# A change to a kernel

A Trainium2 kernel in raw Bass for eight cores. Each change is traced through the code before it is run; then its result is given, and at the end why.

## The inputs

From the reference program:

~~~python
kernel_name = 'mk_adj_preln_d2_adj_r2_4b2689'
~~~

The reference program's inputs, by name, type and shape, before any split over the cores:

~~~text
x: float32 [4096, 128]
adj: float32 [4096, 4096]
L0_gnn_kernel: float32 [128, 128]
L0_gnn_bias: float32 [128]
L0_gnn_beta: float32 [4096]
L1_gnn_W_msg: float32 [128, 128]
L1_gnn_b_msg: float32 [128]
L1_gnn_W_q: float32 [128, 128]
L1_gnn_W_k: float32 [128, 128]
L1_gnn_gate_bias: float32 []
L1_gnn_W_upd: float32 [256, 128]
L1_gnn_b_upd: float32 [128]
L1_gnn_ln_gamma: float32 [128]
L1_gnn_ln_beta: float32 [128]
~~~

## The kernel

This version passes the check below. Parts that the changes do not touch are left out, as marked.

~~~python
import concourse.bass as bass
from concourse import mybir
from contextlib import ExitStack
CORES = 8
P = 128
N = 4096
F = 128
W = N // CORES
BLOCKS = N // W
CHUNKS = N // P
QUAD = W // P
QUADS = CHUNKS // QUAD
PAIR = 2
UNITS = CHUNKS // PAIR
RING = 5
TILE_RING = 5
LN_EPS = 1e-5
NATIVE = {0: range(UNITS), 1: (0,)}
LO_ON_VECTOR_GATED = (0, 3, 7, 11)
LO_ON_VECTOR = (3, 7, 11)
GROUP_START = [0, 4, 8, 12, 16, 24]
GROUP_SIZE = [4, 4, 4, 4, 8, 8]
GROUPS = len(GROUP_SIZE)
GROUP_MAX = max(GROUP_SIZE)
X_AFTER_QUAD = {0: (1, 2), 1: (3,), 2: (4,), 3: (5,)}
ROWS_AFTER_QUAD = 1
WEIGHTS_AFTER_QUAD = 9
GATED_FROM = 2
IN_STREAM = 6
F32 = mybir.dt.float32
F32R = mybir.dt.float32r
ALU = mybir.AluOpType
ACT = mybir.ActivationFunctionType
X_STATS_AT = {1: 3, 3: 4, 5: 5}
X_SHIFT_AT = {1: 2, 2: 3, 4: 4, 6: 5}
PE_G, ACT_G_HI, DVE_G_LO = 3, 7, 11
WARM_UP = 16
(PE_PROJECT, PE_TURN, PE_MESSAGE, PE_MSG_TURN, PE_OWN, PE_QUERY) = 1, 9, 11, 13, 14, 17
(ACT_SUMS, ACT_DEG, ACT_RELU, ACT_TURNED, ACT_MSG, ACT_MSG_OUT, ACT_OWN, ACT_Q_HI) = 3, 1, 11, 14, 16, 18, 19, 21
(DVE_DEG, DVE_RESIDUAL, DVE_SHIFT, DVE_MSGT_LO, DVE_Q_LO) = 1, 5, 7, 17, 20
POOL_RSTD = 7
DVE_OWN = 15
ACT_LOAD = 3
ACT_SQUARE = 7
PE_LOGITS = (3, 9)
ACT_SIGMOID = (8, 14)
DVE_GATE = (9, 14)
AGGREGATE = (11, 14)
FIRST_LATER = 1
def native(b, k):
    return k in NATIVE.get(b, ())
def epilogues(b, k):
    return [(e, k + (b - 1 - e) * UNITS) for e in (b - 2, b - 1) if e >= 0]
def gated(b):
    return b - GATED_FROM if GATED_FROM <= b < GATED_FROM + IN_STREAM else None
def gate_stage(b, k, places):
    x = gated(b)
    return [(x, pr) for pr in range(2)
            if x is not None and k == min(places[pr] + (FIRST_LATER if x == 0 else 0), UNITS - 1)]
SPLIT = [(b, k) for b in range(BLOCKS) for k in range(UNITS) if not native(b, k)]
NATIVES = [(b, k) for b in range(BLOCKS) for k in range(UNITS) if native(b, k)]
LO_VECTOR = [(b, k) for b, k in SPLIT if k in (LO_ON_VECTOR if gated(b) is None else LO_ON_VECTOR_GATED)]
LO_POOL = [u for u in SPLIT if u not in LO_VECTOR]
DEG_OPS = UNITS - 1
def gnn_kernel(nc, x, adj_t, weights, rows, cols, out):
    ctx = ExitStack()
    with ctx:
        def sb(name, shape, dt=F32):
            return ctx.enter_context(nc.sbuf_tensor(name, shape, dt))
        def pb(name, shape):
            return ctx.enter_context(nc.psum_tensor(name, shape, F32))
        def sem(name):
            return ctx.enter_context(nc.semaphore(name))
        adj = sb("adj", [P, RING, QUAD, W])
# ... lines 75 to 80 left out
        msg = sb("msg", [P, CHUNKS, F])
        msgt_hi = sb("msgt_hi", [P, N], F32R)
        msgt_lo = sb("msgt_lo", [P, N], F32R)
        q_hi = sb("q_hi", [P, W], F32R)
# ... lines 85 to 87 left out
        agg_sb = sb("agg_sb", [P, W])
        node_a = sb("node_a", [P, QUAD, F])
        node_b = sb("node_b", [P, W])
        msgt_f = sb("msgt_f", [P, W])
        w_sb = sb("w_sb", [P, 6, F])
        W0, WMSG, WU_H, WU_A, WQ_T, WK_T = (w_sb[:, k, :] for k in range(6))
        rows_sb = sb("rows_sb", [P, 4 * F + 1])
        BIAS0, B_UPD, GAMMA, BETA_LN = (rows_sb[:, k * F:(k + 1) * F] for k in range(4))
        GATE_BIAS = rows_sb[:, 4 * F:4 * F + 1]
        cols_sb = sb("cols_sb", [P, CHUNKS + 1])
        B_MSG = cols_sb[:, CHUNKS:CHUNKS + 1]
        g_hi = sb("g_hi", [P, F], F32R)
        g_lo = sb("g_lo", [P, F], F32R)
        ident = sb("ident", [P, P])
        ones = sb("ones", [P, 1])
        minus_half = sb("minus_half", [P, GROUP_MAX])
        eps = sb("eps", [P, GROUP_MAX])
        stats_sb = sb("stats_sb", [P, QUAD, 6])
        mean_var_sb = sb("mean_var_sb", [P, QUAD, 2])
        ve_sb = sb("ve_sb", [P, 3, QUAD])
        inv_deg = sb("inv_deg", [P, QUAD])
        LN_BLOCK = (stats_sb[:, :, :], mean_var_sb[:, :, :], ve_sb[:, 0, :], ve_sb[:, 1, :], ve_sb[:, 2, :])
        def ln_group(g):
            n = GROUP_SIZE[g]
            room = agg_sb[:, 11 * GROUP_START[g]:11 * (GROUP_START[g] + n)]
            return (room[:, 0:6 * n].rearrange("p (k s) -> p k s", s=6),
                    room[:, 6 * n:8 * n].rearrange("p (k s) -> p k s", s=2),
                    room[:, 8 * n:9 * n], room[:, 9 * n:10 * n], room[:, 10 * n:11 * n])
        agg_ps = pb("agg_ps", [P, 2, W])
# ... lines 117 to 119 left out
        scr = pb("scr", [P, W])
# ... lines 121 to 123 left out
        cols_landed = sem("cols_landed")
        adj_landed = [sem(f"adj_landed{r}") for r in range(RING)]
        gate_adj_landed = sem("gate_adj_landed")
        consts_ready = sem("consts_ready")
        ident_zeroed = sem("ident_zeroed")
        ident_ready = sem("ident_ready")
        bn_done = sem("bn_done")
        stats_ready = sem("stats_ready")
        eps_added = sem("eps_added")
        rstd_ready = sem("rstd_ready")
        shift_ready = sem("shift_ready")
        h_ready = sem("h_ready")
        h_hi_ready = sem("h_hi_ready")
        h_lo_ready = sem("h_lo_ready")
        bias_added = sem("bias_added")
        g_ready = sem("g_ready")
        g_hi_ready = sem("g_hi_ready")
        g_lo_ready = sem("g_lo_ready")
        diagonal_set = sem("diagonal_set")
        deg_added = sem("deg_added")
        deg_copied = sem("deg_copied")
        deg_done = sem("deg_done")
        last_degrees_ready = sem("last_degrees_ready")
        native_used = sem("native_used")
# ... lines 148 to 154 left out
        inv_ready = sem("inv_ready")
# ... lines 156 to 159 left out
        msgt_ready = sem("msgt_ready")
        msgt_copied = sem("msgt_copied")
        msgt_split = sem("msgt_split")
        msg_turned = sem("msg_turned")
        msg_ready = sem("msg_ready")
        own_updated = sem("own_updated")
# ... lines 166 to 181 left out
        def sub(ap, e):
            return ap[:, e * P:(e + 1) * P]
        def nodes(ap, b):
            return ap[:, b * QUAD:(b + 1) * QUAD, :]
        def block_cols(ap, b):
            return ap[:, b * W:(b + 1) * W]
        def by_chunk(ap):
            return ap.rearrange("p (a f) -> p a f", a=QUAD)
        def adj_unit(b, k):
            return adj[:, (b * QUADS + k // 2) % RING, k % 2 * PAIR:(k % 2 + 1) * PAIR, :]
        def gate_tile(x):
            if x < IN_STREAM:
                return gate_adj[:, :, :]
            return adj[:, (BLOCKS * QUADS + x - IN_STREAM) % RING, :, :]
        def gate_pair(x, pr):
            return gate_tile(x)[:, pr * PAIR:(pr + 1) * PAIR, :]
        def logits_of(m):
            return deg_ps if m >= 2 * IN_STREAM and m % 2 else logit_ps
        def half_cols(ap, half):
            return ap[:, half * W // 2:(half + 1) * W // 2]
        def half_nodes(ap, b, half):
            return ap[:, b * QUAD + half * PAIR:b * QUAD + (half + 1) * PAIR, :]
        def last_projected_half(half):
            return scr[:, 0:W // 2] if half == 0 else agg_ps[:, 1, 0:W // 2]
        def last_half(half):
            return agg_ps[:, half, 0:W // 2]
        def ln_half(half):
            pair = slice(half * PAIR, (half + 1) * PAIR)
            return (stats_sb[:, pair, :], mean_var_sb[:, pair, :], ve_sb[:, 0, pair], ve_sb[:, 1, pair],
                    ve_sb[:, 2, pair])
        def landed(eng, d):
            eng.wait_ge(adj_landed[d % RING], 16 * (d // RING + 1))
        def gate_tile_landed(eng, x):
            if x < IN_STREAM:
                eng.wait_ge(gate_adj_landed, 16 * (x + 1))
            else:
                landed(eng, BLOCKS * QUADS + x - IN_STREAM)
        def adj_ready(eng, b, k):
            landed(eng, b * QUADS + k // 2)
            if k // 2 == b:
                eng.wait_ge(diagonal_set, b + 1)
        def wait_lo(eng, unit):
            if unit in LO_POOL:
                eng.wait_ge(lo_pool_ready, LO_POOL.index(unit) + 1)
            else:
                eng.wait_ge(lo_vector_ready, LO_VECTOR.index(unit) + 1)
        def tile_slot(unit):
            return SPLIT.index(unit) % TILE_RING
        def tile_free(eng, unit):
            before = SPLIT.index(unit) - TILE_RING
            if before >= 0:
                eng.wait_ge(split_used, before + 1)
        def group_of(c):
            return max(g for g in range(GROUPS) if GROUP_START[g] <= c)
        def group_cols(ap, g):
            return ap[:, GROUP_START[g]:GROUP_START[g] + GROUP_SIZE[g], :]
        LAST = BLOCKS - 1
        LN_FIRST = GROUPS
        LN_END = LN_FIRST + BLOCKS + 1
        block = ctx.enter_context(nc.Block())
        @block.sync
        def _(sp):
            def tile_done(d):
                b, q = d // QUADS, d % QUADS
                for k in (2 * q, 2 * q + 1):
                    if native(b, k):
                        sp.wait_ge(native_used, NATIVES.index((b, k)) + 1)
                    else:
                        wait_lo(sp, (b, k))
                sp.wait_ge(deg_added, b * DEG_OPS + 2 * q + 1)
            def load(d, b, q):
                if d >= RING:
                    tile_done(d - RING)
                sp.dma_start(adj[:, d % RING, :, :], adj_t[b, q]).then_inc(adj_landed[d % RING], 16)
            def load_x(g):
                sp.dma_start(group_cols(x1, g), group_cols(x, g)).then_inc(x_landed[g], 16)
            load_x(0)
            for d in range(BLOCKS * QUADS):
                load(d, d // QUADS, d % QUADS)
                for g in X_AFTER_QUAD.get(d, ()):
                    load_x(g)
                if d == ROWS_AFTER_QUAD:
                    sp.dma_start(rows_sb[:, :], rows.partition_broadcast(P)).then_inc(rows_landed, 16)
                if d == WEIGHTS_AFTER_QUAD:
                    sp.dma_start(w_sb[:, :, :], weights).then_inc(w_landed, 16)
            for x_tail in range(IN_STREAM, BLOCKS):
                load(BLOCKS * QUADS + x_tail - IN_STREAM, 0, x_tail)
            for half in range(2):
                sp.wait_ge(out_ready, half + 1)
                sp.dma_start(half_cols(out, half), half_nodes(node_a, 0, half).rearrange("p a f -> p (a f)")).then_inc(
                    out_stored, 16)
            sp.wait_ge(out_stored, 32)
        @block.tensor
        def _(pe):
            def split_products(dst, w_hi, w_lo, m_hi, m_lo, start, stop, before_lo=None):
                pe.matmul(dst, w_hi, m_hi, start=start, stop=False)
                pe.matmul(dst, w_lo, m_hi, start=False, stop=False)
                if before_lo is not None:
                    before_lo()
                return pe.matmul(dst, w_hi, m_lo, start=False, stop=stop)
            def neighbour_sums(b, k):
                dst = agg_ps[:, b % 2, :]
                if k == 0 and b >= 2:
                    pe.wait_ge(msg_ready, b - 1)
                unit = (b, k)
                for i in range(PAIR):
                    c = k * PAIR + i
                    start, stop = c == 0, c == CHUNKS - 1
                    if native(b, k):
                        if i == 0:
                            adj_ready(pe, b, k)
                            pe.wait_ge(h_ready, group_of(c) + 1)
                        mm = pe.matmul(dst, msg[:, c, :], adj_unit(b, k)[:, i, :], start=start, stop=stop)
                    else:
                        if i == 0:
                            if b == 1:
                                pe.wait_ge(h_lo_ready, group_of(c) + 1)
                            pe.wait_ge(hi_ready, SPLIT.index(unit) + 1)
                        s = tile_slot(unit)
                        mm = split_products(dst, h_hi[:, c, :], h_lo[:, c, :], tile_hi[:, s, i, :], tile_lo[:, s, i, :],
                                            start, stop, (lambda: wait_lo(pe, unit)) if i == 0 else None)
                mm.then_inc(native_used if native(b, k) else split_used, 1)
            def project(e):
                spare = agg_ps[:, e % 2, :]
                pe.wait_ge(sums_copied, e + 1)
                pe.wait_ge(deg_done, e + 1)
                if e == 0:
                    pe.wait_ge(w_landed, 16)
                else:
                    pe.wait_ge(msgt_copied, 2 * e)
                for a in range(QUAD):
                    pe.matmul(spare[:, a:a + 1], sub(deg_sb, a), ones[:, 0:1], start=True, stop=True)
                for a in range(QUAD):
                    mm = pe.matmul(sub(scr, a), sub(agg_sb, a), W0, start=True, stop=True)
                mm.then_inc(projected, 1)
            def turn(e):
                pe.wait_ge(h2_ready, e + 1)
                for a in range(QUAD):
                    mm = pe.transpose(sub(agg_ps[:, e % 2, :], a), node_a[:, a, :], ident[:, :])
                mm.then_inc(h2_turned, 1)
            def message(e):
                pe.wait_ge(h2t_ready, e + 1)
                pe.matmul(scr[:, :], WMSG, node_b[:, :], start=True, stop=True).then_inc(msgt_ready, 1)
# ... lines 325 to 329 left out
            def own_update():
                pe.wait_ge(h2t_ready, 1)
                for a in range(QUAD):
                    mm = pe.matmul(sub(logit_ps[:, 1, :], a), sub(node_b, a), WU_H, start=True, stop=True)
                mm.then_inc(own_updated, 1)
            def query():
                pe.wait_ge(g_lo_ready, 1)
                pe.wait_ge(msgt_split, 1)
                split_products(logit_ps[:, 0, :], g_hi[:, :], g_lo[:, :], block_cols(msgt_hi, 0),
                               block_cols(msgt_lo, 0), True, True).then_inc(q_ready, 1)
# ... lines 340 to 356 left out
            def aggregate(x, pr, parts=(0, 1)):
# ... lines 358 to 363 left out
                if parts[-1] == PAIR - 1:
                    mm.then_inc(pair_used, 1)
            def last_degrees():
                pe.wait_ge(deg_done, BLOCKS)
                pe.wait_ge(msg_ready, LAST)
                for a in range(QUAD):
                    mm = pe.matmul(agg_ps[:, 0, a:a + 1], sub(deg_sb, a), ones[:, 0:1], start=True, stop=True)
                mm.then_inc(last_degrees_ready, 1)
            def last_project(half):
                pe.wait_ge(sums_copied, BLOCKS + half)
                if half == 0:
                    pe.wait_ge(msgt_copied, 2 * LAST)
                else:
                    pe.wait_ge(sums_copied, BLOCKS + 1)
                for i in range(PAIR):
                    mm = pe.matmul(sub(last_projected_half(half), i), sub(agg_sb, half * PAIR + i), W0, start=True,
                                   stop=True)
                mm.then_inc(projected, 1)
            def last_turn(half):
                pe.wait_ge(h2_ready, BLOCKS + half)
                for i in range(PAIR):
                    mm = pe.transpose(sub(last_half(half), i), node_a[:, half * PAIR + i, :], ident[:, :])
                mm.then_inc(h2_turned, 1)
            def last_message(half):
                pe.wait_ge(h2t_ready, BLOCKS + half)
                pe.matmul(last_half(half), WMSG, half_cols(node_b, half), start=True,
                          stop=True).then_inc(msgt_ready, 1)
# ... lines 391 to 395 left out
            def epilogue(e, k):
                if k == PE_PROJECT:
                    project(e)
                if k == PE_TURN:
                    turn(e)
                if k == PE_MESSAGE:
                    message(e)
                if k == PE_MSG_TURN:
                    message_turn(e)
                if k == PE_OWN and e == 0:
                    own_update()
                if k == PE_QUERY and e == 0:
                    query()
            pe.wait_ge(consts_ready, 3)
            pe.wait_ge(ident_ready, 1)
            for _ in range(WARM_UP):
                pe.matmul(scr[:, 0:P], ident[:, :], ident[:, :], start=True, stop=True)
            for b in range(BLOCKS):
                for k in range(UNITS):
                    neighbour_sums(b, k)
                    if b == 1 and k == PE_G:
                        pe.matmul(logit_ps[:, 0, 0:F], WQ_T, WK_T, start=True, stop=True).then_inc(g_ready, 1)
                    for e, place in epilogues(b, k):
                        epilogue(e, place)
# ... lines 420 to 449 left out
        def _(act):
# ... lines 451 to 455 left out
            def h_group(g):
                _, _, _, rstd, shift = ln_group(g)
                act.wait_ge(shift_ready, g + 1)
                for n in range(GROUP_SIZE[g]):
                    c = GROUP_START[g] + n
                    i = act.activation(msg[:, c, :], x1[:, c, :], ACT.Relu, bias=shift[:, n:n + 1],
                                       scale=rstd[:, n:n + 1])
                i.then_inc(h_ready, 1)
            def h_part_hi(g):
                act.wait_ge(h_ready, g + 1)
                act.activation(group_cols(h_hi, g), group_cols(msg, g), ACT.Copy).then_inc(h_hi_ready, 1)
            def adj_hi(b, k):
                unit = (b, k)
                if native(b, k):
                    return
                adj_ready(act, b, k)
                tile_free(act, unit)
                act.activation(tile_hi[:, tile_slot(unit), :, :], adj_unit(b, k), ACT.Copy).then_inc(hi_ready, 1)
            def copy_degrees(e):
                act.wait_ge(deg_added, (e + 1) * DEG_OPS)
                if e:
                    act.wait_ge(projected, e)
                act.activation(deg_sb[:, :], deg_ps[:, 0, :], ACT.Copy).then_inc(deg_copied, 1)
            def copy_sums(e):
                last = (e, UNITS - 1)
                if native(*last):
                    act.wait_ge(native_used, NATIVES.index(last) + 1)
                else:
                    act.wait_ge(split_used, SPLIT.index(last) + 1)
                if e:
                    act.wait_ge(projected, e)
                act.activation(agg_sb[:, :], agg_ps[:, e % 2, :], ACT.Copy).then_inc(sums_copied, 1)
            def relu(e):
                act.wait_ge(shift_ready, LN_FIRST + e + 1)
                if e:
                    act.wait_ge(h2_turned, e)
# ... lines 492 to 495 left out
            def turned(e):
                act.wait_ge(h2_turned, e + 1)
                if e:
                    act.wait_ge(msgt_ready, e)
                if e == 1:
                    act.wait_ge(own_updated, 1)
                act.activation(node_b[:, :], agg_ps[:, e % 2, :], ACT.Copy).then_inc(h2t_ready, 1)
            def message_copy(e):
                act.wait_ge(msgt_ready, e + 1)
                if e:
                    act.wait_ge(msg_turned, e)
                    act.wait_ge(msgt_split, e)
                act.activation(msgt_f[:, :], scr[:, :], ACT.Identity, bias=B_MSG).then_inc(msgt_copied, 1)
                act.activation(block_cols(msgt_hi, e), scr[:, :], ACT.Identity, bias=B_MSG).then_inc(msgt_copied, 1)
            def message_out(e):
                act.wait_ge(msg_turned, e + 1)
                if e == 0:
                    act.wait_ge(h_lo_ready, GROUPS)
                    act.wait_ge(native_used, len(NATIVES))
                act.activation(nodes(msg, e), by_chunk(agg_ps[:, e % 2, :]), ACT.Copy).then_inc(msg_ready, 1)
            def own_copy():
                act.wait_ge(own_updated, 1)
                act.activation(u1[:, :, :], by_chunk(logit_ps[:, 1, :]), ACT.Copy).then_inc(own_copied, 1)
            def query_hi():
                act.wait_ge(q_ready, 1)
                act.activation(q_hi[:, :], logit_ps[:, 0, :], ACT.Copy).then_inc(q_hi_ready, 1)
            def square(x):
                gate_tile_landed(act, x)
                act.activation(gate_tile(x), gate_tile(x), ACT.Square).then_inc(squared, 1)
# ... lines 525 to 529 left out
            def epilogue(e, k):
                if k == ACT_DEG:
                    copy_degrees(e)
                if k == ACT_SUMS:
                    copy_sums(e)
                if k == ACT_RELU:
                    relu(e)
                if k == ACT_TURNED:
                    turned(e)
                if k == ACT_MSG:
                    message_copy(e)
                if k == ACT_MSG_OUT:
                    message_out(e)
                if k == ACT_OWN and e == 0:
                    own_copy()
                if k == ACT_Q_HI and e == 0:
                    query_hi()
            for g in range(GROUPS):
                h_group(g)
                if g:
                    h_part_hi(g - 1)
            h_part_hi(GROUPS - 1)
            act.wait_ge(rows_landed, 16)
            act.wait_ge(cols_landed, 16)
            for b in range(BLOCKS):
                for k in range(UNITS):
                    adj_hi(b, k)
                    for e, place in epilogues(b, k):
                        epilogue(e, place)
                    if k == ACT_LOAD and gated(b) is not None:
                        load_gate_adj(gated(b))
                    if b == 1 and k == ACT_G_HI:
                        act.wait_ge(g_ready, 1)
                        act.activation(g_hi[:, :], logit_ps[:, 0, 0:F], ACT.Copy).then_inc(g_hi_ready, 1)
                    if gated(b) is not None and k == ACT_SQUARE:
                        square(gated(b))
# ... lines 566 to 570 left out
            message_out(LAST - 1)
            square(LAST)
            act.wait_ge(split_used, len(SPLIT))
            act.wait_ge(projected, LAST)
            for half in range(2):
                act.activation(half_cols(agg_sb, half), half_cols(agg_ps[:, 1, :], half), ACT.Copy).then_inc(
                    sums_copied, 1)
            act.wait_ge(h2_turned, LAST)
            for half in range(2):
                if half == 0:
                    sigmoid(LAST - 1, 0)
                act.wait_ge(shift_ready, LN_FIRST + BLOCKS + half)
                for i in range(PAIR):
                    a = half * PAIR + i
# ... lines 585 to 611 left out
        def _(dve):
            dve.memset(ones[:, :], 1.0).then_inc(consts_ready, 1)
            dve.memset(minus_half[:, :], -0.5).then_inc(consts_ready, 1)
            dve.memset(eps[:, :], LN_EPS).then_inc(consts_ready, 1)
            def layer_stats(parts, n, ln):
                for k, part in enumerate(parts):
                    i = dve.bn_stats(ln[0][:, k, :], part)
                i.then_inc(bn_done, 1)
                dve.wait_ge(bn_done, n + 1)
                for k in range(len(parts)):
                    i = dve.bn_aggr(ln[1][:, k, :], ln[0][:, k, :])
                i.then_inc(stats_ready, 1)
            def layer_shift(n, ln):
                dve.wait_ge(rstd_ready, n + 1)
                dve.scalar_tensor_tensor(out=ln[4], in0=ln[1][:, :, 0], scalar=-1.0, in1=ln[3], op0=ALU.mult,
                                         op1=ALU.mult).then_inc(shift_ready, 1)
            def x_stats(g):
                dve.wait_ge(x_landed[g], 16)
                layer_stats([x1[:, GROUP_START[g] + n, :] for n in range(GROUP_SIZE[g])], g, ln_group(g))
            def set_diagonal(b):
                landed(dve, b * QUADS + b)
                for a in range(QUAD):
                    at = sub(adj[:, (b * QUADS + b) % RING, a, :], a)
                    c = b * QUAD + a
                    i = dve.scalar_tensor_tensor(out=at, in0=ident[:, :], scalar=cols_sb[:, c:c + 1], in1=at,
                                                 op0=ALU.mult, op1=ALU.add)
                i.then_inc(diagonal_set, 1)
            def add_degrees(b, k):
                if k == 0:
                    return
                if k == 1 or k % 2 == 0:
                    adj_ready(dve, b, k)
                here = adj_unit(b, k)
                if k == 1:
                    if b:
                        dve.wait_ge(deg_done, b)
                    dve.tensor_tensor(deg_ps[:, :, :], adj_unit(b, 0), here, ALU.add).then_inc(deg_added, 1)
                    return
                dve.wait_ge(deg_added, b * DEG_OPS + k - 1)
                dve.tensor_tensor(deg_ps[:, :, :], deg_ps[:, :, :], here, ALU.add).then_inc(deg_added, 1)
            def finish_degrees(b):
                dve.wait_ge(deg_copied, b + 1)
                dve.tensor_tensor(deg_sb[:, :], deg_ps[:, 1, :], deg_sb[:, :], ALU.add).then_inc(deg_done, 1)
            def part_lo(b, k):
                unit = (b, k)
                dve.wait_ge(hi_ready, SPLIT.index(unit) + 1)
                s = tile_slot(unit)
                dve.tensor_tensor(tile_lo[:, s, :, :], adj_unit(b, k), tile_hi[:, s, :, :].bitcast(F32),
                                  ALU.subtract).then_inc(lo_vector_ready, 1)
            def residual(e):
                dve.wait_ge(projected, e + 1)
                dve.reciprocal(inv_deg[:, :], agg_ps[:, e % 2, 0:QUAD]).then_inc(inv_ready, 1)
                dve.wait_ge(inv_ready, e + 1)
                dve.wait_ge(bias_added, group_of(e * QUAD) + 1)
                for a in range(QUAD):
                    c = e * QUAD + a
                    i = dve.scalar_tensor_tensor(out=x1[:, c, :], in0=sub(scr, a), scalar=inv_deg[:, a:a + 1],
                                                 in1=x1[:, c, :], op0=ALU.mult, op1=ALU.add)
                i.then_inc(x1_ready, 1)
                dve.wait_ge(x1_ready, e + 1)
                if e:
                    dve.wait_ge(h2_ready, e)
                layer_stats([x1[:, e * QUAD + a, :] for a in range(QUAD)], LN_FIRST + e, LN_BLOCK)
            def message_t_lo(e):
                dve.wait_ge(msgt_copied, 2 * (e + 1))
                dve.tensor_tensor(block_cols(msgt_lo, e), msgt_f[:, :], block_cols(msgt_hi, e).bitcast(F32),
                                  ALU.subtract).then_inc(msgt_split, 1)
            def own_terms():
                dve.wait_ge(own_copied, 1)
                dve.tensor_tensor(u1[:, :, :], u1[:, :, :], B_UPD.unsqueeze(1).broadcast_to([P, QUAD, F]),
                                  ALU.add).then_inc(u1_ready, 1)
                dve.wait_ge(h2_ready, 1)
                dve.tensor_tensor(nodes(x1, 0), nodes(x1, 0), BETA_LN.unsqueeze(1).broadcast_to([P, QUAD, F]),
                                  ALU.add).then_inc(beta_added, 1)
            def query_lo():
                dve.wait_ge(q_hi_ready, 1)
                dve.tensor_tensor(q_lo[:, :], logit_ps[:, 0, :], q_hi[:, :].bitcast(F32),
                                  ALU.subtract).then_inc(q_lo_ready, 1)
            def gates(x, pr):
                m = 2 * x + pr
                dve.wait_ge(squared, x + 1)
                dve.wait_ge(sig_ready, m + 1)
                dve.tensor_tensor(gate_pair(x, pr), gate_pair(x, pr), logits_of(m)[:, :, :],
                                  ALU.mult).then_inc(gate_ready, 1)
            def epilogue(e, k):
                if k == DVE_RESIDUAL:
                    residual(e)
                if k == DVE_SHIFT:
                    layer_shift(LN_FIRST + e, LN_BLOCK)
                if k == DVE_MSGT_LO:
                    message_t_lo(e)
                if k == DVE_Q_LO and e == 0:
                    query_lo()
            x_stats(0)
            layer_shift(0, ln_group(0))
            dve.wait_ge(cols_landed, 16)
            dve.wait_ge(ident_ready, 1)
            set_diagonal(0)
            x_stats(1)
            x_stats(2)
            layer_shift(1, ln_group(1))
            for b in range(BLOCKS):
                for k in range(UNITS):
                    if (b, k) in LO_VECTOR:
                        part_lo(b, k)
                    if b and k == max(2 * b - 2, 1):
                        set_diagonal(b)
                    if b and k == DVE_DEG:
                        finish_degrees(b - 1)
                    add_degrees(b, k)
                    if b == 0 and k in X_STATS_AT:
                        x_stats(X_STATS_AT[k])
                    if b == 0 and k in X_SHIFT_AT:
                        layer_shift(X_SHIFT_AT[k], ln_group(X_SHIFT_AT[k]))
                    if b == 1 and k == DVE_G_LO:
                        dve.wait_ge(g_hi_ready, 1)
                        dve.tensor_tensor(g_lo[:, :], logit_ps[:, 0, 0:F], g_hi[:, :].bitcast(F32),
                                          ALU.subtract).then_inc(g_lo_ready, 1)
                        dve.wait_ge(rows_landed, 16)
                    for e, place in epilogues(b, k):
# ... lines 732 to 736 left out
            message_t_lo(LAST - 1)
            finish_degrees(LAST)
            dve.wait_ge(last_degrees_ready, 1)
            dve.reciprocal(inv_deg[:, :], agg_ps[:, 0, 0:QUAD]).then_inc(inv_ready, 1)
            dve.wait_ge(inv_ready, BLOCKS)
            dve.wait_ge(bias_added, GROUPS)
            dve.wait_ge(h2_ready, LAST)
            for half in range(2):
# ... lines 745 to 754 left out
            def last_turned(half):
                dve.wait_ge(h2_turned, BLOCKS + half)
                dve.tensor_copy(half_cols(node_b, half), last_half(half)).then_inc(h2t_ready, 1)
            layer_shift(LN_FIRST + LAST, ln_half(0))
            gates(LAST - 1, 0)
            layer_shift(LN_FIRST + LAST + 1, ln_half(1))
            dve.wait_ge(msgt_ready, LAST)
            last_turned(0)
            gates(LAST - 1, 1)
            last_turned(1)
            for half in range(2):
                dve.wait_ge(msgt_copied, 2 * (BLOCKS + half))
                dve.tensor_tensor(half_cols(block_cols(msgt_lo, LAST), half), half_cols(msgt_f, half),
                                  half_cols(block_cols(msgt_hi, LAST), half).bitcast(F32),
                                  ALU.subtract).then_inc(msgt_split, 1)
            for half in range(2):
                gates(LAST, half)
# ... lines 772 to 791 left out
        def _(pool):
            pool.memset(ident[:, :], 0.0).then_inc(ident_zeroed, 1)
            pool.wait_ge(ident_zeroed, 1)
            pool.affine_select(out=ident[:, :], in_=ident[:, :], compare_op=ALU.not_equal, fill=1.0, base=0,
                               pattern=[[-1, P]], channel_multiplier=1).then_inc(ident_ready, 1)
            pool.wait_ge(consts_ready, 3)
            def inv_std(n, ln):
                rows_n = ln[2].shape[1]
                pool.wait_ge(stats_ready, n + 1)
                pool.tensor_tensor(ln[2], ln[1][:, :, 1], eps[:, 0:rows_n], ALU.add).then_inc(eps_added, 1)
                pool.wait_ge(eps_added, n + 1)
                pool.tensor_tensor(ln[3], ln[2], minus_half[:, 0:rows_n], ALU.pow).then_inc(rstd_ready, 1)
            def h_part_lo(g):
                pool.wait_ge(h_hi_ready, g + 1)
                pool.tensor_tensor(group_cols(h_lo, g), group_cols(msg, g), group_cols(h_hi, g).bitcast(F32),
                                   ALU.subtract).then_inc(h_lo_ready, 1)
            def add_bias(g):
                pool.wait_ge(h_ready, g + 1)
                here = group_cols(x1, g)
                pool.tensor_tensor(here, here, BIAS0.unsqueeze(1).broadcast_to([P, GROUP_SIZE[g], F]),
                                   ALU.add).then_inc(bias_added, 1)
            def adj_lo(b, k):
                unit = (b, k)
                pool.wait_ge(hi_ready, SPLIT.index(unit) + 1)
                s = tile_slot(unit)
                pool.tensor_tensor(tile_lo[:, s, :, :], adj_unit(b, k), tile_hi[:, s, :, :].bitcast(F32),
                                   ALU.subtract).then_inc(lo_pool_ready, 1)
            inv_std(0, ln_group(0))
            inv_std(1, ln_group(1))
            inv_std(2, ln_group(2))
            pool.wait_ge(rows_landed, 16)
            add_bias(0)
            inv_std(3, ln_group(3))
            add_bias(1)
            h_part_lo(0)
            h_part_lo(1)
            inv_std(4, ln_group(4))
            add_bias(2)
            h_part_lo(2)
            inv_std(5, ln_group(5))
            add_bias(3)
            h_part_lo(3)
            add_bias(4)
            h_part_lo(4)
            h_part_lo(5)
            add_bias(5)
            for b in range(BLOCKS):
                for k in range(UNITS):
                    if (b, k) in LO_POOL:
                        adj_lo(b, k)
                    if b > 0 and k == POOL_RSTD:
                        inv_std(LN_FIRST + b - 1, LN_BLOCK)
            for first in (LN_FIRST + LAST, LN_END):
                for half in range(2):
                    inv_std(first + half, ln_half(half))
def kernel(x, adj, L0_gnn_kernel, L0_gnn_bias, L0_gnn_beta, L1_gnn_W_msg, L1_gnn_b_msg, L1_gnn_W_q, L1_gnn_W_k,
           L1_gnn_gate_bias, L1_gnn_W_upd, L1_gnn_b_upd, L1_gnn_ln_gamma, L1_gnn_ln_beta):
    import numpy as _np
# ... lines 850 to 874 left out
    args = [nc.dram_tensor(k, v.shape, _mybir.dt.from_np(v.dtype), kind="ExternalInput").ap()
            for k, v in in_maps[0].items()]
    out = nc.dram_tensor("out_0", (P, W), _mybir.dt.float32, kind="ExternalOutput").ap()
# ... lines 878 to 882 left out
~~~

## The check

Each version is built for the chip and then run in the instruction-level simulator with its race detector on. The run must end, and the outputs must be finite and agree with the reference within bounds. A version can fail by a data race, a semaphore race, a deadlock, NaN or inf, wrong values, a read of memory that it has not written, or a refusal by the build. The simulator fills memory that was never written with NaN and refuses most reads of bytes that still belong to an earlier tile.

## Change 1, to the kernel above

~~~diff
--- before.py
+++ after.py
@@ -15,13 +15,12 @@
 RING = 5
 TILE_RING = 5
 LN_EPS = 1e-5
-NATIVE = {0: range(UNITS), 1: (0,)}
-LO_ON_VECTOR_GATED = (0, 3, 7, 11)
+NATIVE = {b: range(UNITS) if b == 0 else (14, 15) for b in range(BLOCKS)}
+LO_ON_VECTOR_GATED = (3, 7, 11)
 LO_ON_VECTOR = (3, 7, 11)
 GROUP_START = [0, 4, 8, 12, 16, 24]
 GROUP_SIZE = [4, 4, 4, 4, 8, 8]
 GROUPS = len(GROUP_SIZE)
-GROUP_MAX = max(GROUP_SIZE)
 X_AFTER_QUAD = {0: (1, 2), 1: (3,), 2: (4,), 3: (5,)}
 ROWS_AFTER_QUAD = 1
 WEIGHTS_AFTER_QUAD = 9
@@ -32,14 +31,14 @@
 ALU = mybir.AluOpType
 ACT = mybir.ActivationFunctionType
 X_STATS_AT = {1: 3, 3: 4, 5: 5}
-X_SHIFT_AT = {1: 2, 2: 3, 4: 4, 6: 5}
 PE_G, ACT_G_HI, DVE_G_LO = 3, 7, 11
 WARM_UP = 16
 (PE_PROJECT, PE_TURN, PE_MESSAGE, PE_MSG_TURN, PE_OWN, PE_QUERY) = 1, 9, 11, 13, 14, 17
 (ACT_SUMS, ACT_DEG, ACT_RELU, ACT_TURNED, ACT_MSG, ACT_MSG_OUT, ACT_OWN, ACT_Q_HI) = 3, 1, 11, 14, 16, 18, 19, 21
-(DVE_DEG, DVE_RESIDUAL, DVE_SHIFT, DVE_MSGT_LO, DVE_Q_LO) = 1, 5, 7, 17, 20
+(DVE_DEG, DVE_RESIDUAL, DVE_MSGT_LO, DVE_Q_LO) = 1, 5, 17, 20
 POOL_RSTD = 7
 DVE_OWN = 15
+PE_DIAGONAL, ACT_DIAGONAL = (6, 12), (4, 10)
 ACT_LOAD = 3
 ACT_SQUARE = 7
 PE_LOGITS = (3, 9)
@@ -96,12 +95,12 @@
         GATE_BIAS = rows_sb[:, 4 * F:4 * F + 1]
         cols_sb = sb("cols_sb", [P, CHUNKS + 1])
         B_MSG = cols_sb[:, CHUNKS:CHUNKS + 1]
-        g_hi = sb("g_hi", [P, F], F32R)
-        g_lo = sb("g_lo", [P, F], F32R)
+        g_hi = q_hi[:, 0:F]
+        g_lo = q_hi[:, F:2 * F]
         ident = sb("ident", [P, P])
+        diagonal = sb("diagonal", [P, PAIR, P])
         ones = sb("ones", [P, 1])
-        minus_half = sb("minus_half", [P, GROUP_MAX])
-        eps = sb("eps", [P, GROUP_MAX])
+        minus_half = sb("minus_half", [P, max(GROUP_SIZE)])
         stats_sb = sb("stats_sb", [P, QUAD, 6])
         mean_var_sb = sb("mean_var_sb", [P, QUAD, 2])
         ve_sb = sb("ve_sb", [P, 3, QUAD])
@@ -130,6 +129,7 @@
         bn_done = sem("bn_done")
         stats_ready = sem("stats_ready")
         eps_added = sem("eps_added")
+        mean_negated = sem("mean_negated")
         rstd_ready = sem("rstd_ready")
         shift_ready = sem("shift_ready")
         h_ready = sem("h_ready")
@@ -139,7 +139,9 @@
         g_ready = sem("g_ready")
         g_hi_ready = sem("g_hi_ready")
         g_lo_ready = sem("g_lo_ready")
-        diagonal_set = sem("diagonal_set")
+        diagonal_ready = sem("diagonal_ready")
+        diagonal_used = sem("diagonal_used")
+        degrees_summed = sem("degrees_summed")
         deg_added = sem("deg_added")
         deg_copied = sem("deg_copied")
         deg_done = sem("deg_done")
@@ -218,8 +220,6 @@
                 landed(eng, BLOCKS * QUADS + x - IN_STREAM)
         def adj_ready(eng, b, k):
             landed(eng, b * QUADS + k // 2)
-            if k // 2 == b:
-                eng.wait_ge(diagonal_set, b + 1)
         def wait_lo(eng, unit):
             if unit in LO_POOL:
                 eng.wait_ge(lo_pool_ready, LO_POOL.index(unit) + 1)
@@ -301,6 +301,14 @@
                         mm = split_products(dst, h_hi[:, c, :], h_lo[:, c, :], tile_hi[:, s, i, :], tile_lo[:, s, i, :],
                                             start, stop, (lambda: wait_lo(pe, unit)) if i == 0 else None)
                 mm.then_inc(native_used if native(b, k) else split_used, 1)
+            def add_diagonal(b, half):
+                pe.wait_ge(diagonal_ready, 2 * b + half + 1)
+                pe.wait_ge(h_ready, group_of(b * QUAD) + 1)
+                for i in range(PAIR):
+                    a = half * PAIR + i
+                    mm = pe.matmul(sub(agg_ps[:, b % 2, :], a), msg[:, b * QUAD + a, :], diagonal[:, i, :], start=False,
+                                   stop=False)
+                mm.then_inc(diagonal_used, 1)
             def project(e):
                 spare = agg_ps[:, e % 2, :]
                 pe.wait_ge(sums_copied, e + 1)
@@ -308,7 +316,7 @@
                 if e == 0:
                     pe.wait_ge(w_landed, 16)
                 else:
-                    pe.wait_ge(msgt_copied, 2 * e)
+                    pe.wait_ge(msgt_split, e)
                 for a in range(QUAD):
                     pe.matmul(spare[:, a:a + 1], sub(deg_sb, a), ones[:, 0:1], start=True, stop=True)
                 for a in range(QUAD):
@@ -372,7 +380,7 @@
             def last_project(half):
                 pe.wait_ge(sums_copied, BLOCKS + half)
                 if half == 0:
-                    pe.wait_ge(msgt_copied, 2 * LAST)
+                    pe.wait_ge(msgt_split, LAST)
                 else:
                     pe.wait_ge(sums_copied, BLOCKS + 1)
                 for i in range(PAIR):
@@ -406,13 +414,15 @@
                     own_update()
                 if k == PE_QUERY and e == 0:
                     query()
-            pe.wait_ge(consts_ready, 3)
+            pe.wait_ge(consts_ready, 2)
             pe.wait_ge(ident_ready, 1)
             for _ in range(WARM_UP):
                 pe.matmul(scr[:, 0:P], ident[:, :], ident[:, :], start=True, stop=True)
             for b in range(BLOCKS):
                 for k in range(UNITS):
                     neighbour_sums(b, k)
+                    if k in PE_DIAGONAL:
+                        add_diagonal(b, PE_DIAGONAL.index(k))
                     if b == 1 and k == PE_G:
                         pe.matmul(logit_ps[:, 0, 0:F], WQ_T, WK_T, start=True, stop=True).then_inc(g_ready, 1)
                     for e, place in epilogues(b, k):
@@ -471,6 +481,13 @@
                 adj_ready(act, b, k)
                 tile_free(act, unit)
                 act.activation(tile_hi[:, tile_slot(unit), :, :], adj_unit(b, k), ACT.Copy).then_inc(hi_ready, 1)
+            def set_diagonal(b, half):
+                if b or half:
+                    act.wait_ge(diagonal_used, 2 * b + half)
+                for i in range(PAIR):
+                    c = b * QUAD + half * PAIR + i
+                    scale_op = act.activation(diagonal[:, i, :], ident[:, :], ACT.Identity, scale=cols_sb[:, c:c + 1])
+                scale_op.then_inc(diagonal_ready, 1)
             def copy_degrees(e):
                 act.wait_ge(deg_added, (e + 1) * DEG_OPS)
                 if e:
@@ -551,9 +568,12 @@
             h_part_hi(GROUPS - 1)
             act.wait_ge(rows_landed, 16)
             act.wait_ge(cols_landed, 16)
+            act.wait_ge(ident_ready, 1)
             for b in range(BLOCKS):
                 for k in range(UNITS):
                     adj_hi(b, k)
+                    if k in ACT_DIAGONAL:
+                        set_diagonal(b, ACT_DIAGONAL.index(k))
                     for e, place in epilogues(b, k):
                         epilogue(e, place)
                     if k == ACT_LOAD and gated(b) is not None:
@@ -612,7 +632,6 @@
         def _(dve):
             dve.memset(ones[:, :], 1.0).then_inc(consts_ready, 1)
             dve.memset(minus_half[:, :], -0.5).then_inc(consts_ready, 1)
-            dve.memset(eps[:, :], LN_EPS).then_inc(consts_ready, 1)
             def layer_stats(parts, n, ln):
                 for k, part in enumerate(parts):
                     i = dve.bn_stats(ln[0][:, k, :], part)
@@ -621,21 +640,9 @@
                 for k in range(len(parts)):
                     i = dve.bn_aggr(ln[1][:, k, :], ln[0][:, k, :])
                 i.then_inc(stats_ready, 1)
-            def layer_shift(n, ln):
-                dve.wait_ge(rstd_ready, n + 1)
-                dve.scalar_tensor_tensor(out=ln[4], in0=ln[1][:, :, 0], scalar=-1.0, in1=ln[3], op0=ALU.mult,
-                                         op1=ALU.mult).then_inc(shift_ready, 1)
             def x_stats(g):
                 dve.wait_ge(x_landed[g], 16)
                 layer_stats([x1[:, GROUP_START[g] + n, :] for n in range(GROUP_SIZE[g])], g, ln_group(g))
-            def set_diagonal(b):
-                landed(dve, b * QUADS + b)
-                for a in range(QUAD):
-                    at = sub(adj[:, (b * QUADS + b) % RING, a, :], a)
-                    c = b * QUAD + a
-                    i = dve.scalar_tensor_tensor(out=at, in0=ident[:, :], scalar=cols_sb[:, c:c + 1], in1=at,
-                                                 op0=ALU.mult, op1=ALU.add)
-                i.then_inc(diagonal_set, 1)
             def add_degrees(b, k):
                 if k == 0:
                     return
@@ -658,10 +665,15 @@
                 s = tile_slot(unit)
                 dve.tensor_tensor(tile_lo[:, s, :, :], adj_unit(b, k), tile_hi[:, s, :, :].bitcast(F32),
                                   ALU.subtract).then_inc(lo_vector_ready, 1)
+            def inverse_degrees(e, sums):
+                dve.tensor_tensor(inv_deg[:, :], sums, cols_sb[:, e * QUAD:(e + 1) * QUAD],
+                                  ALU.add).then_inc(degrees_summed, 1)
+                dve.wait_ge(degrees_summed, e + 1)
+                dve.reciprocal(inv_deg[:, :], inv_deg[:, :]).then_inc(inv_ready, 1)
+                dve.wait_ge(inv_ready, e + 1)
             def residual(e):
                 dve.wait_ge(projected, e + 1)
-                dve.reciprocal(inv_deg[:, :], agg_ps[:, e % 2, 0:QUAD]).then_inc(inv_ready, 1)
-                dve.wait_ge(inv_ready, e + 1)
+                inverse_degrees(e, agg_ps[:, e % 2, 0:QUAD])
                 dve.wait_ge(bias_added, group_of(e * QUAD) + 1)
                 for a in range(QUAD):
                     c = e * QUAD + a
@@ -674,8 +686,9 @@
                 layer_stats([x1[:, e * QUAD + a, :] for a in range(QUAD)], LN_FIRST + e, LN_BLOCK)
             def message_t_lo(e):
                 dve.wait_ge(msgt_copied, 2 * (e + 1))
-                dve.tensor_tensor(block_cols(msgt_lo, e), msgt_f[:, :], block_cols(msgt_hi, e).bitcast(F32),
-                                  ALU.subtract).then_inc(msgt_split, 1)
+                dve.scalar_tensor_tensor(out=block_cols(msgt_lo, e), in0=scr[:, :], scalar=B_MSG,
+                                         in1=block_cols(msgt_hi, e).bitcast(F32), op0=ALU.add,
+                                         op1=ALU.subtract).then_inc(msgt_split, 1)
             def own_terms():
                 dve.wait_ge(own_copied, 1)
                 dve.tensor_tensor(u1[:, :, :], u1[:, :, :], B_UPD.unsqueeze(1).broadcast_to([P, QUAD, F]),
@@ -696,33 +709,23 @@
             def epilogue(e, k):
                 if k == DVE_RESIDUAL:
                     residual(e)
-                if k == DVE_SHIFT:
-                    layer_shift(LN_FIRST + e, LN_BLOCK)
                 if k == DVE_MSGT_LO:
                     message_t_lo(e)
                 if k == DVE_Q_LO and e == 0:
                     query_lo()
             x_stats(0)
-            layer_shift(0, ln_group(0))
-            dve.wait_ge(cols_landed, 16)
-            dve.wait_ge(ident_ready, 1)
-            set_diagonal(0)
             x_stats(1)
             x_stats(2)
-            layer_shift(1, ln_group(1))
+            dve.wait_ge(cols_landed, 16)
             for b in range(BLOCKS):
                 for k in range(UNITS):
                     if (b, k) in LO_VECTOR:
                         part_lo(b, k)
-                    if b and k == max(2 * b - 2, 1):
-                        set_diagonal(b)
                     if b and k == DVE_DEG:
                         finish_degrees(b - 1)
                     add_degrees(b, k)
                     if b == 0 and k in X_STATS_AT:
                         x_stats(X_STATS_AT[k])
-                    if b == 0 and k in X_SHIFT_AT:
-                        layer_shift(X_SHIFT_AT[k], ln_group(X_SHIFT_AT[k]))
                     if b == 1 and k == DVE_G_LO:
                         dve.wait_ge(g_hi_ready, 1)
                         dve.tensor_tensor(g_lo[:, :], logit_ps[:, 0, 0:F], g_hi[:, :].bitcast(F32),
@@ -737,8 +740,7 @@
             message_t_lo(LAST - 1)
             finish_degrees(LAST)
             dve.wait_ge(last_degrees_ready, 1)
-            dve.reciprocal(inv_deg[:, :], agg_ps[:, 0, 0:QUAD]).then_inc(inv_ready, 1)
-            dve.wait_ge(inv_ready, BLOCKS)
+            inverse_degrees(LAST, agg_ps[:, 0, 0:QUAD])
             dve.wait_ge(bias_added, GROUPS)
             dve.wait_ge(h2_ready, LAST)
             for half in range(2):
@@ -755,9 +757,7 @@
             def last_turned(half):
                 dve.wait_ge(h2_turned, BLOCKS + half)
                 dve.tensor_copy(half_cols(node_b, half), last_half(half)).then_inc(h2t_ready, 1)
-            layer_shift(LN_FIRST + LAST, ln_half(0))
             gates(LAST - 1, 0)
-            layer_shift(LN_FIRST + LAST + 1, ln_half(1))
             dve.wait_ge(msgt_ready, LAST)
             last_turned(0)
             gates(LAST - 1, 1)
@@ -794,13 +794,20 @@
             pool.wait_ge(ident_zeroed, 1)
             pool.affine_select(out=ident[:, :], in_=ident[:, :], compare_op=ALU.not_equal, fill=1.0, base=0,
                                pattern=[[-1, P]], channel_multiplier=1).then_inc(ident_ready, 1)
-            pool.wait_ge(consts_ready, 3)
-            def inv_std(n, ln):
+            pool.wait_ge(consts_ready, 2)
+            def inv_std(n, ln, shifted):
                 rows_n = ln[2].shape[1]
                 pool.wait_ge(stats_ready, n + 1)
-                pool.tensor_tensor(ln[2], ln[1][:, :, 1], eps[:, 0:rows_n], ALU.add).then_inc(eps_added, 1)
+                pool.tensor_scalar(ln[2], ln[1][:, :, 1], LN_EPS, None, ALU.add).then_inc(eps_added, 1)
+                if shifted:
+                    pool.tensor_scalar(ln[4], ln[1][:, :, 0], -1.0, None, ALU.mult).then_inc(mean_negated, 1)
                 pool.wait_ge(eps_added, n + 1)
                 pool.tensor_tensor(ln[3], ln[2], minus_half[:, 0:rows_n], ALU.pow).then_inc(rstd_ready, 1)
+            def normaliser(n, ln):
+                inv_std(n, ln, True)
+                pool.wait_ge(rstd_ready, n + 1)
+                pool.wait_ge(mean_negated, n + 1)
+                pool.tensor_tensor(ln[4], ln[4], ln[3], ALU.mult).then_inc(shift_ready, 1)
             def h_part_lo(g):
                 pool.wait_ge(h_hi_ready, g + 1)
                 pool.tensor_tensor(group_cols(h_lo, g), group_cols(msg, g), group_cols(h_hi, g).bitcast(F32),
@@ -816,19 +823,19 @@
                 s = tile_slot(unit)
                 pool.tensor_tensor(tile_lo[:, s, :, :], adj_unit(b, k), tile_hi[:, s, :, :].bitcast(F32),
                                    ALU.subtract).then_inc(lo_pool_ready, 1)
-            inv_std(0, ln_group(0))
-            inv_std(1, ln_group(1))
-            inv_std(2, ln_group(2))
+            normaliser(0, ln_group(0))
+            normaliser(1, ln_group(1))
+            normaliser(2, ln_group(2))
             pool.wait_ge(rows_landed, 16)
             add_bias(0)
-            inv_std(3, ln_group(3))
+            normaliser(3, ln_group(3))
             add_bias(1)
             h_part_lo(0)
             h_part_lo(1)
-            inv_std(4, ln_group(4))
+            normaliser(4, ln_group(4))
             add_bias(2)
             h_part_lo(2)
-            inv_std(5, ln_group(5))
+            normaliser(5, ln_group(5))
             add_bias(3)
             h_part_lo(3)
             add_bias(4)
@@ -840,10 +847,11 @@
                     if (b, k) in LO_POOL:
                         adj_lo(b, k)
                     if b > 0 and k == POOL_RSTD:
-                        inv_std(LN_FIRST + b - 1, LN_BLOCK)
-            for first in (LN_FIRST + LAST, LN_END):
-                for half in range(2):
-                    inv_std(first + half, ln_half(half))
+                        normaliser(LN_FIRST + b - 1, LN_BLOCK)
+            for half in range(2):
+                normaliser(LN_FIRST + LAST + half, ln_half(half))
+            for half in range(2):
+                inv_std(LN_END + half, ln_half(half), False)
 def kernel(x, adj, L0_gnn_kernel, L0_gnn_bias, L0_gnn_beta, L1_gnn_W_msg, L1_gnn_b_msg, L1_gnn_W_q, L1_gnn_W_k,
            L1_gnn_gate_bias, L1_gnn_W_upd, L1_gnn_b_upd, L1_gnn_ln_gamma, L1_gnn_ln_beta):
     import numpy as _np
~~~

### Trace

1. Inventory, in diff order.
 - `NATIVE` now covers all of block 0 and units 14 and 15 of blocks 1 to 7. `LO_ON_VECTOR_GATED` drops 0; `GROUP_MAX` goes.
 - `X_SHIFT_AT` and `DVE_SHIFT` go; `PE_DIAGONAL` and `ACT_DIAGONAL` appear.
 - `g_hi`, `g_lo` become views of `q_hi`; `diagonal` is new; `eps` goes.
 - Semaphores: `mean_negated`, `diagonal_ready`, `diagonal_used`, `degrees_summed` added; `diagonal_set` removed, also from `adj_ready`.
 - PE: `add_diagonal` writes `agg_ps[:, b % 2, :]`; `project` and `last_project` wait for `msgt_split`; `consts_ready` target is 2.
 - ACT: `set_diagonal` writes `diagonal`.
 - DVE: shift and diagonal work removed; `inverse_degrees` added; `message_t_lo` reads `scr`.
 - Pool: `normaliser` computes rstd and shift.

2. Counts under the new `NATIVE`. `NATIVES` holds 16 entries for block 0 and 2 each for blocks 1 to 7, so 16 + 14 = 30. `SPLIT` holds 7 × 14 = 98. Formerly `NATIVES` held 17, the last being (1, 0). The last is now (7, 15).

3. Users of `native_used`. `tile_done` and `copy_sums` take an index: (0,15) gives 16, (1,15) gives 18, (2,15) gives 20. PE increments in unit order, and these follow it. One more user exists, in `message_out`, which the diff leaves alone: `if e == 0: ... act.wait_ge(native_used, len(NATIVES))`. Its target is now 30. Can PE reach 30 before that wait must pass?

4. Where `message_out(0)` runs. `ACT_MSG_OUT` is 18, and `epilogues(b, k)` gives k + (b-1-e)·16, so e = 0 and place 18 mean b = 2, k = 2. ACT issues it after `adj_hi(2, 2)`. Its increment is `msg_ready` to 1.

5. Where PE stands. `neighbour_sums(2, 0)` begins with `if k == 0 and b >= 2: pe.wait_ge(msg_ready, b - 1)`, a wait for 1. By then PE has finished natives of block 0 (16) and (1,14), (1,15), so `native_used` is 18. The next native increment is at (2, 14), behind this wait on the same queue.

6. The only printed increment of `msg_ready` at this stage is in `message_out`. ACT waits for 30 with 18 present; PE waits for 1 with 0 present. Each holds the other. In the version before, 17 was met at (1, 0), so the cycle is new. Nothing on DVE, Pool or SP increments `native_used`. The cycle depends on no timing.

7. Is the point reached, or does something earlier stop it? The start: DVE now does `x_stats(0)`, `(1)`, `(2)` without waits on Pool. Pool `normaliser(0)` waits `stats_ready` 1, writes `ln[2]` and `ln[4]`, waits `eps_added` 1, does the power, then waits `rstd_ready` 1 and `mean_negated` 1 before the product. Every Pool read-after-write has its wait. All operands are SBUF, legal for Pool.

8. Startup ordering between engines. `normaliser(3)` sits after `add_bias(0)`, which needs `h_ready` 1 from ACT, fed by shift 0. `normaliser(4)` sits after `h_part_lo(1)`, which needs `h_hi_ready` 2; ACT gives it after `h_group(2)`, fed by shift 2. `normaliser(5)` sits after `h_part_lo(2)`, needing `h_hi_ready` 3 after `h_group(3)`. No cycle. The final Pool calls are indices 13, 14 shifted and 15, 16 unshifted, so the counts stay contiguous.

9. Diagonal handshake. ACT (0,4) writes with no wait besides `ident_ready` and `cols_landed`, giving `diagonal_ready` 1; PE (0,6) waits 1 and brings `diagonal_used` to 1; ACT (0,10) waits 1 and gives 2; PE (0,12) waits 2. For b = 1, ACT (1,4) waits 2, met by (0,12); ACT (1,10) waits 3, met by PE (1,6), whose split tiles up to unit 6 ACT already issued. For b = 7 the waits are 14 and 15, the same pattern. This closes.

10. Accumulation. `add_diagonal` uses `start=False, stop=False` at k = 6 and 12, between c = 0 (start) and c = 31 (stop), in the block's own bank. Epilogue e = b-1 uses the other bank. The product msg · diag(col) lands at the column of each node, while `inverse_degrees` adds `cols_sb[:, e*QUAD:(e+1)*QUAD]`, four columns against four sums. Consistent; `degrees_summed` and `inv_ready` order the in-place reciprocal.

11. `diagonal_set` waits removed: do readers still agree? `adj` is no longer altered in the main blocks, so `landed` alone covers the remaining readers. DVE's `ident_ready` wait goes with its only printed `ident` use.

12. `message_t_lo` reads `scr` after `msgt_copied` 2(e+1), thus after both ACT reads of that bank. The next PE write, `project(e+1)`, waits `msgt_split` e+1. DVE issues it at (e+2, 1), after `finish_degrees(e+1)`, whose `deg_copied` comes from ACT (e+2, 1). No cycle. One PSUM input, `scr`; `B_MSG` is a scalar, and all SBUF operands start at partition 0. `message_turn` is left out; `message_out` reads its result from `agg_ps`.

13. `q_hi` alias. `query_hi` writes over `g_hi` and `g_lo` after `q_ready`, which `query` raises on its last matmul; `query` waits `g_lo_ready`. Closed.

14. Tile ring in block 1 and on to (2, 2). ACT (2,0), (2,1), (2,2) are indices 14 to 16, waiting `split_used` 10 to 12; PE reaches 14 by the end of block 1. `project(0)` at PE (1,1) needs `sums_copied` 1 from ACT (1,3), index 3 with no ring wait. So ACT reaches `message_out(0)`.

15. Native units of later blocks read `msg` chunks 28 to 31, which `message_out` for blocks 0 to 6 never writes. That explains the intent, but the old target in `message_out` still names all natives.

16. Weighing. No printed line shows a race or refusal before block 2; left-out `relu`, `message_turn` and `load_gate_adj` cannot raise `native_used` from 18 to 30 while PE is held. The circular wait between ACT's `native_used` 30 and PE's `msg_ready` 1 is certain on every schedule. The forecast is a deadlock at the start of block 2.

Verdict before the run: it deadlocks (chance of passing: 2 in 100).

### Result

The version deadlocked.

~~~text
DeadlockException: Deadlock detected!
simulate(): machine quiescent with 14 timeline(s) still parked — deadlock:
  Core 0: PE waits for ACT, ACT waits for PE.
  Core 0: PE is stuck at I-578 (EventSemaphore, just before kernel.py:277): msg_ready (Sem155) is 0 and must be >= 1. ACT I-1865 (Activation, kernel.py:532) would add 1, but ACT is stuck at it; 8 more instructions would add to it.
  Core 0: ACT is stuck at I-1865 (Activation, kernel.py:532): native_used (Sem138) is 18 and must be >= 30. PE I-750 (Matmult, kernel.py:294) would add 1, but comes 132 i
~~~

## Trying a fix

Steps 3 to 6 found this fault: ACT I-1865 wants `native_used` 30 with 18 present, and PE I-578 wants `msg_ready` 1. The same slip sits after ACT's unit loop: `split_used` 98 now ends at (7,13), before (7,14) and (7,15) add to the sums it copies.

~~~diff
--- before.py
+++ after.py
@@ -529,5 +529,5 @@
                 if e == 0:
                     act.wait_ge(h_lo_ready, GROUPS)
-                    act.wait_ge(native_used, len(NATIVES))
+                    act.wait_ge(native_used, len(NATIVE[0]))
                 act.activation(nodes(msg, e), by_chunk(agg_ps[:, e % 2, :]), ACT.Copy).then_inc(msg_ready, 1)
             def own_copy():
@@ -592,4 +592,5 @@
             square(LAST)
             act.wait_ge(split_used, len(SPLIT))
+            act.wait_ge(native_used, len(NATIVES))
             act.wait_ge(projected, LAST)
             for half in range(2):
~~~

`native_used` 16 is reached in block 0, so PE's wait opens. Later native units read chunks 28 to 31 only, which `message_out` of blocks 0 to 6 never writes. The added wait for 30 is met at (7,15), with no PE wait on ACT's final copies before it. The risk is a fault hidden until now, likely in left-out tail lines where the layer statistics buffers are reused after the shift moved to Pool. Chance of passing: 80 in 100.

The patched version passed the check.

The pass confirms that the cycle is gone and that no other fault shows in the check; the patched version was not run on a chip. The patch cures the fault and gives up no part of the change. Count 16 holds ACT no longer than before, since `copy_sums(0)` already waited for it. The added wait for 30 before the final sums copy was not tested alone. The forecast's remark on statistics buffers was a guess at left-out lines, and the pass shows no such fault.

## Why change 1 failed

The deciding rule comes from the code: a wait is never met when the increments it needs stand, on the partner's queue, behind a wait that only a later instruction of the waiting engine can meet. Before the change the last native unit was (1, 0), so the target `len(NATIVES)` was 17 and already met when `message_out(0)` ran.

A second rule decides the final sums copy: a wait covers only the matmuls issued up to the increment it counts. Before the change the last split unit was (7, 15), so the `split_used` wait covered the whole block. Of the waits printed in the failing version, only the early target of `message_out(0)`, ahead on ACT's queue, stood in for that cover (a few lines before the copy are left out), so lowering the target calls for a wait at the copy itself.

A chip would be harmed by the deadlock too: the same semaphore waits hang it, and the Trainium skill's "Debugging Trainium Hangs" lists unsatisfiable waits as a cause (not run).

The trace in hindsight. The forecast was right and by the real cause. Steps 3 to 6 decided it, and step 14 showed that ACT gets there, which the message confirms. Recounted and correct: 98 split units, ring waits 10 to 12, diagonal waits 14 and 15, layer indices 13 to 16.

Step 3 listed the users of `native_used`, but no step examined the final sums copy, which waits for `split_used` and `projected` and not for `native_used`. The first run could settle nothing about the parts of steps 9 to 13 that need PE from block 2 on, such as the `q_hi` alias, because PE stopped before (2, 0). The patched version ran through those blocks and passed, which agrees with these steps. The left-out `message_turn` did not carry the verdict.

To carry over. When a change adds members to a list whose `len` is a wait target, recompute that target at each wait and compare it with the count the incrementing engine can reach before it needs the waiter. If the target is then lowered, check which later reads had relied on the larger wait.
